# A change to a kernel

A Trainium2 kernel in raw Bass. Each change is traced through the code before it is run; then its result is given, and at the end why.

## The inputs

From the reference program:

~~~python
kernel_name = 'mk_gnn_preln_d2_gnn_r32_c0e4cc'
~~~

The reference program's inputs, by name, type and shape:

~~~text
x: float32 [3125, 256]
src: int32 [53125]
dst: int32 [53125]
edge_type_16: int32 [53125]
L0_gnn_U: float32 [4, 256, 16]
L0_gnn_Dmat: float32 [256, 256]
L0_gnn_head_w: float32 [4]
L1_gnn_relvectors: float32 [16, 256]
L1_gnn_w_ih: float32 [768, 256]
L1_gnn_w_hh: float32 [768, 256]
L1_gnn_b_ih: float32 [768]
L1_gnn_b_hh: float32 [768]
~~~

## The kernel

This version passes the check below. Parts that the changes do not touch are left out, as marked.

~~~python
import concourse.bass as bass
from concourse import mybir
from contextlib import ExitStack
FRONT = 192
PAD_NODE = 1 << 20
WINDOW = 125
TILES = 18
BIG = 1.0e30
HALO_EDGES = 128
def gnn_kernel(nc, x, edges, U, Dmat, head_w, rel, w_ih, w_hh, b_ih, b_hh, out):
    fp32, int32, bf16 = mybir.dt.float32, mybir.dt.int32, mybir.dt.bfloat16
    ALU, ACT = mybir.AluOpType, mybir.ActivationFunctionType
    AXX = mybir.AxisListType.X
    N, D = x.shape
    K, _, R = U.shape
    KR = K * R
    RELS = rel.shape[0]
    G3 = w_ih.shape[0]
    W, C = WINDOW, TILES
    NW = N // W
    SPAN = C * 128
    EP = edges.shape[1]
    E = EP - FRONT - SPAN - 256
    EF = E // W
    CH = D // 128
    HALO = 3 * HALO_EDGES + 2
    BLOCKS = -(-E // SPAN)
    CHUNKS = [(0, 8), (8, 16), (16, 18)]
    CHUNKS2 = [(0, 8), (8, 16), (16, 18)]
    PAIRS = NW // 2
    EPS, THRESH = 1e-5, 0.5 * 0.1
    assert N == NW * W and NW % 4 == 1 and BLOCKS <= NW and E == EF * W and C == CHUNKS[-1][1]
    ctx = ExitStack()
    with ctx:
        def sb(name, shape, dt=fp32):
            return ctx.enter_context(nc.sbuf_tensor(name, shape, dt))
        def sem(name):
            return ctx.enter_context(nc.semaphore(name))
        zu_table = nc.dram_tensor("zu_table", [N, KR], fp32, kind="Internal").ap()
        h2_table = nc.dram_tensor("h2_table", [N, D], fp32, kind="Internal").ap()
        logit_table = nc.dram_tensor("logit_table", [K, BLOCKS * SPAN], fp32, kind="Internal").ap()
        most_table = nc.dram_tensor("most_table", [N, K], fp32, kind="Internal").ap()
# ... lines 43 to 45 left out
        cnt_rows = sb("cnt_rows", [KR + RELS + 1, N])
        src_col = sb("src_col", [128, NW, C], int32)
        dst_col = sb("dst_col", [128, NW, C])
        kind_col = sb("kind_col", [128, NW, C])
# ... lines 50 to 60 left out
        UV = sb("UV", [KR, D])
        VV = sb("VV", [128, CH, D])
        shared = sb("shared", [128, 2 * C * D])
        SH = shared[:, :]
        def part(p, at, n, dt=fp32):
            v = SH[0:p, at:at + n]
            return v if dt == fp32 else v.bitcast(dt)
        rows_i = part(3 * C, 0, NW * 128, int32)
        rows_f = part(3 * C, NW * 128, NW * 128)
# ... lines 70 to 74 left out
        ohT = part(W, 2 * SPAN, SPAN // 2).bitcast(bf16)
        zs = [part(128, 3 * SPAN + h * C * KR, C * KR) for h in range(2)]
        assert 3 * SPAN + 2 * C * KR <= 2 * C * D
        any_dst_row, any_row, any_mask, any_masked = (part(W, n * SPAN, SPAN, dt) for n, dt in
# ... lines 79 to 81 left out
        any_near = part(128, 2 * BLOCKS * C, BLOCKS * C)
        hg = [part(128, h * C * D, C * D).rearrange("p (j d) -> p j d", j=C) for h in range(2)]
        setup = sb("setup", [128, 3536])
        def carve(region, p, sizes):
            at, views = 0, []
            for q, size in zip(p, sizes):
                n = size if isinstance(size, int) else size[0] * size[1]
                v = region[0:q, at:at + n]
                views.append(v if isinstance(size, int) else v.rearrange("p (a b) -> p a b", a=size[0]))
                at += n
            return views
# ... lines 93 to 95 left out
        SUMS = KR + K + RELS
        layer = sb("layer", [128, 3440])
        zu3 = sb("zu3", [W, 3, KR], bf16)
        rest = sb("rest", [W, 2, KR])
        prod, V, cut = carve(layer, (128, 128, K * C), (C * KR, (C, SUMS), (2, HALO)))
        cntT, h2T, redT, rz, nn, dd, outs = carve(layer, (KR + RELS + 1, 128, 128, W, W, W, W),
                                                  ((2, W), CH * W, CH * W, (2, 2 * D), D, D, (2, D)))
        cnt = sb("cnt", [W, NW])
# ... lines 104 to 133 left out
        most_e = sb("most_e", [128, C * K])
        sidx = sb("sidx", [128, 2, C], int32)
        L = sb("L", [128, C + 2, K])
        runs = sb("runs", [K * C, 2, 256])
# ... lines 138 to 147 left out
        banks = [ctx.enter_context(nc.psum_tensor(f"bank{i}", [128, 512], fp32)) for i in range(8)]
        def ps(i, p, a, b):
            return banks[i][0:p, a:b]
# ... lines 151 to 167 left out
        p_relw = sem("p_relw")
        g_zs = [[sem(f"g_zs{h}{c}") for c in range(3)] for h in range(2)]
        g_h = [[sem(f"g_h{h}{c}") for c in range(4)] for h in range(2)]
        c_pool = sem("c_pool")
        c_ident = sem("c_ident")
# ... lines 173 to 202 left out
        l_dense = sem("l_dense")
        hrow_made = sem("hrow_made")
        hrow_turned = sem("hrow_turned")
        hTw_kept = sem("hTw_kept")
        p_wT = sem("p_wT")
        a_wT = sem("a_wT")
        v_bias = sem("v_bias")
        oht_made = sem("oht_made")
        oh_made = sem("oh_made")
        zu3_made = sem("zu3_made")
        ohk_made = sem("ohk_made")
        cut_raw = sem("cut_raw")
        cut_made = sem("cut_made")
        zd_made = [sem(f"zd_made{c}") for c in range(3)]
        means_made = sem("means_made")
        turned_made = sem("turned_made")
        cnt_kept = sem("cnt_kept")
        prod_made = sem("prod_made")
        L_made = sem("L_made")
        LT_made = sem("LT_made")
        runs_made = sem("runs_made")
        segmax_made = sem("segmax_made")
        mT_made = sem("mT_made")
        dif_made = sem("dif_made")
        P_made = sem("P_made")
        V_made = sem("V_made")
        agg_made = sem("agg_made")
        den_made = sem("den_made")
        meansT_made = sem("meansT_made")
        grad_made = sem("grad_made")
        x1_made = sem("x1_made")
        stat_made = sem("stat_made")
        var_made = sem("var_made")
        ln_made = sem("ln_made")
        rsw_made = sem("rsw_made")
        h2_made = sem("h2_made")
        sidx_made = sem("sidx_made")
        oh2_made = sem("oh2_made")
        red_made = sem("red_made")
        red_kept = sem("red_kept")
        h2T_made = sem("h2T_made")
        h2T_kept = sem("h2T_kept")
        cntT_kept = sem("cntT_kept")
        gates_made = sem("gates_made")
        rz_made = sem("rz_made")
        nn_pre = sem("nn_pre")
        nn_made = sem("nn_made")
        mix = sem("mix")
        out_made = sem("out_made")
        any_in = sem("any_in")
        any_cast = sem("any_cast")
        any_zero = sem("any_zero")
        any_idx = sem("any_idx")
        any_g = sem("any_g")
        any_prod = sem("any_prod")
        any_L_made = sem("any_L_made")
        any_L_out = sem("any_L_out")
        l_any_dst = sem("l_any_dst")
        l_any_row = sem("l_any_row")
        any_masks = sem("any_masks")
        any_tops = sem("any_tops")
        any_most_made = sem("any_most_made")
        any_row_used = sem("any_row_used")
        any_most_out = sem("any_most_out")
        any_dif = sem("any_dif")
        any_P = sem("any_P")
        any_V = sem("any_V")
        any_ohk = sem("any_ohk")
        any_oh = sem("any_oh")
        any_agg_made = sem("any_agg_made")
        any_agg_kept = sem("any_agg_kept")
        any_red_made = sem("any_red_made")
        any_red_kept = sem("any_red_kept")
        CREDIT = 2
        FREE = 1
        SPLIT = 6
        GRP = 512 // (3 * C)
        GROUPS = [(a, min(a + GRP, NW)) for a in range(0, NW, GRP)]
        WC = G3 // 128
        block = ctx.enter_context(nc.Block())
        def flat(t3, t, n):
            f = t3.rearrange("p a b -> p (a b)") if len(t3.shape) == 3 else t3
            return f[:, bass.ds(t * n, n)]
        def windows(eng, body):
            with eng.Fori(0, PAIRS) as i:
                body(2 * i, i, 0)
                body(2 * i + 1, i, 1)
            body(NW - 1, PAIRS, 0)
        def load_rows(eng, a, b, loaded):
            with eng.Fori(a, b) as t:
                first = eng.value_load(starts[0:1, bass.ds(t, 1)], min_val=0, max_val=E)
                rows = edges[0, bass.ds(first + FRONT, SPAN)]
                eng.dma_start(rows_i[:, bass.ds(t * 128, 128)],
                              bass.AP(edges.tensor, rows.offset, [[EP, 3], [128, C], [1, 128]])).then_inc(loaded, 16)
        def overlapped(eng, step):
            step(0, 0, 0, True, False)
            with eng.Fori(0, PAIRS - 1) as i:
                step(2 * i + 1, i, 1, False, False)
                step(2 * i + 2, i + 1, 0, False, False)
            step(NW - 2, PAIRS - 1, 1, False, False)
            step(NW - 1, PAIRS, 0, False, True)
        def way(eng, windowed, by_blocks):
            eng.wait_ge(flag_ready, 1)
            eng.nop(nofuse=True)
            unsuited = eng.value_load(general[0:1, 0:1], min_val=0, max_val=1)
            with eng.If(unsuited < 1):
                windowed()
            with eng.Else():
                by_blocks()
        @block.sync
        def _(sp):
            for off, to, loaded in ((0, dcur, l_dst), (1, dnext, l_next), (HALO_EDGES + 1, dfar, l_next)):
                sp.dma_start(to, edges[1, FRONT + off:FRONT + off + E].rearrange("(p f) -> p f", p=W)).then_inc(loaded, 16)
            for i in range(5):
                a, b = i * NW // 5, (i + 1) * NW // 5
# ... lines 318 to 324 left out
            def load_window(t, h):
                first = sp.value_load(starts[0:1, bass.ds(t, 1)], min_val=0, max_val=E)
                one = edges[1, bass.ds(first + FRONT, SPAN)]
                sp.dma_start(dst_bc[h], bass.AP(edges.tensor, one.offset, [[0, W], [1, SPAN]])).then_inc(l_bc[h], 16)
                hal = edges[1, bass.ds(first + FRONT - 129, (C - 1) * 128 + HALO)]
                sp.dma_start(halo_i[:, h, :], bass.AP(edges.tensor, hal.offset,
                                                      [[128, C], [0, K], [1, HALO]])).then_inc(l_halo[h], 16)
            for i in range(5):
                a, b = i * NW // 5, (i + 1) * NW // 5
                sp.wait_ge(v_zu, b + CREDIT)
                sp.dma_start(zu_table[a * W:b * W, :].rearrange("(t p) d -> p t d", p=W), zus[:, a:b, :]).then_inc(st_zu, 16)
            def load_gru():
                sp.wait_ge(v_head, 6)
                for n, w in enumerate((w_ih, w_hh)):
                    sp.dma_start(wrow[:, n * WC:(n + 1) * WC, :], w.rearrange("(c p) d -> p c d", p=128)).then_inc(l_gru, 16)
                    sp.dma_start(brow[:, n, :], (b_ih, b_hh)[n].rearrange("(a d) -> a d", a=1)).then_inc(l_gru, 16)
                sp.dma_start(rels[:, :], rel).then_inc(l_gru, 16)
            def store_h2(t, h):
                sp.wait_ge(h2_made, t + 1)
                sp.dma_start(h2_table[bass.ds(t * W, W), :], h2s[:, h, :]).then_inc(st_h2, 16)
                sp.wait_ge(st_h2, 16 * (t + 1))
                sp.sem_inc(h2s_free, 1)
            def prefetch(t, h):
                sp.wait_ge(oht_made, t + 1)
                sp.wait_ge(cut_raw, t + 1)
                load_window(t + 2, h)
                store_h2(t, h)
            def load_h2(t, h):
                sp.dma_start(h2s[:, h, :], h2_table[bass.ds(t * W, W), :]).then_inc(l_h2[h], 16)
            def out_window(t, h):
                sp.wait_ge(out_made, t + 1)
                sp.dma_start(out[bass.ds(t * W, W), :], outs[:, h, :]).then_inc(st_out, 16)
                sp.wait_ge(st_out, 16 * (t + 1))
                sp.sem_inc(outs_free, 1)
            def turn(t, h):
                out_window(t, h)
                load_h2(t + 2, h)
            def place_relations():
                sp.wait_ge(v_bias, 3)
                sp.wait_ge(a_relw, 2)
                sp.dma_start(relw[KR:KR + RELS, :], relw_low[:, :]).then_inc(l_bias, 16)
                sp.dma_start(relw[KR + RELS:KR + RELS + 1, :], bfull[:, :]).then_inc(l_bias, 16)
            def second_layer():
                load_h2(0, 0)
                load_h2(1, 1)
                with sp.Fori(0, PAIRS - 1) as i:
                    turn(2 * i, 0)
                    turn(2 * i + 1, 1)
                turn(NW - 3, 0)
                out_window(NW - 2, 1)
                out_window(NW - 1, 0)
                sp.wait_ge(st_out, 16 * NW)
            def windowed():
                load_window(0, 0)
                load_window(1, 1)
                load_gru()
                with sp.Fori(0, PAIRS - 1) as i:
                    prefetch(2 * i, 0)
                    prefetch(2 * i + 1, 1)
                prefetch(NW - 3, 0)
                store_h2(NW - 2, 1)
                store_h2(NW - 1, 0)
                place_relations()
                second_layer()
            def by_blocks():
                load_gru()
                place_relations()
                for n, to in enumerate((src_col[:, 0:BLOCKS, :], any_dst_i, any_kind_i)):
                    sp.dma_start(to, edges[n, FRONT:FRONT + BLOCKS * SPAN].rearrange(
                        "(q p j) -> p q j", p=128, j=C)).then_inc(any_in, 16)
                with sp.Fori(0, BLOCKS) as q:
# ... lines 396 to 401 left out
                    one = edges[1, bass.ds(q * SPAN + FRONT, SPAN)]
                    sp.dma_start(any_dst_row, bass.AP(edges.tensor, one.offset, [[0, W], [1, SPAN]])).then_inc(l_any_dst, 16)
                    for k in range(K):
                        if k:
                            sp.wait_ge(any_row_used, q * K + k + FREE)
                        one = logit_table[k, bass.ds(q * SPAN, SPAN)]
                        sp.dma_start(any_row, bass.AP(logit_table.tensor, one.offset, [[0, W], [1, SPAN]])).then_inc(l_any_row, 16)
                sp.wait_ge(any_most_made, BLOCKS * K * NW + FREE)
                sp.dma_start(most_table.rearrange("(t p) k -> p t k", p=W), any_most[:, :, :]).then_inc(any_most_out, 16)
                with sp.Fori(0, PAIRS) as i:
                    store_h2(2 * i, 0)
                    store_h2(2 * i + 1, 1)
                store_h2(NW - 1, 0)
                second_layer()
            load_rows(sp, *GROUPS[2], l_rows[2])
            sp.wait_ge(a_col, 9)
            way(sp, windowed, by_blocks)
        @block.gpsimd
        def _(pool):
            nc.gpsimd.iota(win_first[:, :], pattern=[[W, NW]], base=0, channel_multiplier=0,
                           allow_small_or_imprecise_dtypes=True).then_inc(c_first, 1)
            nc.gpsimd.memset(ident[:, :], 0.0).then_inc(c_pool, 1)
            nc.gpsimd.iota(iota_w[:, :], pattern=[[1, 128]], base=0, channel_multiplier=0,
                           allow_small_or_imprecise_dtypes=True).then_inc(c_const, 1)
            nc.gpsimd.iota(iota_p[:, :], pattern=[[0, 1]], base=0, channel_multiplier=1,
                           allow_small_or_imprecise_dtypes=True).then_inc(c_const, 1)
            nc.gpsimd.iota(node_id[:, :], pattern=[[W, NW]], base=0, channel_multiplier=1,
                           allow_small_or_imprecise_dtypes=True).then_inc(c_const, 1)
            nc.gpsimd.memset(ones[:, :], 1.0).then_inc(c_const, 1)
            nc.gpsimd.memset(eps_col[:, :], EPS).then_inc(c_const, 1)
            nc.gpsimd.memset(cnt_rows[:, :], 1.0).then_inc(c_const, 1)
            nc.gpsimd.memset(relw_low[:, :], 0.0).then_inc(c_const, 1)
            nc.gpsimd.memset(L[:, :, :], -BIG).then_inc(c_const, 1)
            pool.wait_ge(c_pool, 1)
            nc.gpsimd.affine_select(out=ident[:, :], in_=ident[:, :], compare_op=ALU.not_equal, fill=1.0,
                                    base=0, pattern=[[-1, 128]], channel_multiplier=1).then_inc(c_ident, 1)
            def gather(t, i, h, table, to, width, done, layer):
                if layer == 0:
                    pool.wait_ge(V_made, t + 1)
                else:
                    pool.wait_ge(red_made, t + 1)
                pool.nop(nofuse=True)
                nc.gpsimd.tensor_copy(sidx[:, h, :], flat(src_col[:, :, :], t, C)).then_inc(sidx_made, 1)
                pool.wait_ge(sidx_made, layer * NW + t + 1)
                pool.nop(nofuse=True)
                for c, (a, b) in enumerate((CHUNKS, CHUNKS2)[layer]):
                    for j in range(a, b):
                        nc.gpsimd.indirect_dma_start(
                            out=to(h, j), out_offset=None, in_=table,
                            in_offset=bass.IndirectOffsetOnAxis(ap=sidx[:, h, j:j + 1], axis=0),
                        ).then_inc(done[h][c], 16)
            def windowed():
                pool.wait_ge(a_col, 1)
                pool.wait_ge(st_zu, 16 * 5)
                windows(pool, lambda t, i, h: gather(
                    t, i, h, zu_table, lambda h, j: zs[h][:, j * KR:(j + 1) * KR], KR, g_zs, 0))
                pool.wait_ge(st_h2, 16 * NW)
                windows(pool, lambda t, i, h: gather(
                    t, i, h, h2_table, lambda h, j: hg[h][:, j, :], D, g_h, 1))
            def block_gather(q, n, index, table, to):
                nc.gpsimd.tensor_copy(sidx[:, n % 2, :], index[:, bass.ds(q * C, C)]).then_inc(any_idx, 1)
                def rows():
                    for j in range(C):
                        nc.gpsimd.indirect_dma_start(
                            out=to(j), out_offset=None, in_=table,
                            in_offset=bass.IndirectOffsetOnAxis(ap=sidx[:, n % 2, j:j + 1], axis=0),
                        ).then_inc(any_g, 16)
                return rows
            def by_blocks():
                sources = src_col[:, :, :].rearrange("p q j -> p (q j)")
                pool.wait_ge(st_zu, 16 * 5)
                pool.wait_ge(any_in, 48)
                pool.wait_ge(any_cast, 4)
                with pool.Fori(0, BLOCKS) as q:
                    pool.wait_ge(any_L_made, q + FREE)
                    pool.nop(nofuse=True)
                    a = block_gather(q, 0, sources, zu_table, lambda j: zs[0][:, j * KR:(j + 1) * KR])
                    b = block_gather(q, 1, any_near_i, zu_table, lambda j: zs[1][:, j * KR:(j + 1) * KR])
                    pool.wait_ge(any_idx, 2 * q + 2)
                    pool.nop(nofuse=True)
                    a()
                    b()
                pool.wait_ge(any_most_out, 16)
                with pool.Fori(0, BLOCKS) as q:
                    pool.wait_ge(any_agg_made, q * NW + FREE)
                    pool.nop(nofuse=True)
                    a = block_gather(q, 0, sources, zu_table, lambda j: zs[0][:, j * KR:(j + 1) * KR])
                    b = block_gather(q, 1, any_near_i, most_table, lambda j: most_e[:, j * K:(j + 1) * K])
                    pool.wait_ge(any_idx, 2 * BLOCKS + 2 * q + 2)
                    pool.nop(nofuse=True)
                    a()
                    b()
                pool.wait_ge(st_h2, 16 * NW)
                with pool.Fori(0, BLOCKS) as q:
                    pool.wait_ge(any_red_made, q * NW + FREE)
                    pool.nop(nofuse=True)
                    a = block_gather(q, 0, sources, h2_table, lambda j: hg[0][:, j, :])
                    pool.wait_ge(any_idx, 4 * BLOCKS + q + 1)
                    pool.nop(nofuse=True)
                    a()
            pool.wait_ge(starts_ready, 1)
# ... lines 503 to 505 left out
        def _(dve):
            dve.sem_inc(V_made, CREDIT)
            dve.sem_inc(v_zu, CREDIT)
            dve.wait_ge(c_first, 1)
            nc.vector.tensor_scalar(half_below[:, :], win_first[0:W, :], -0.5, None, ALU.add).then_inc(v_half, 1)
# ... lines 511 to 538 left out
            def turn_h(t, h):
                dve.wait_ge(p_hT, t + 1 + CREDIT)
                nc.vector.tensor_copy(hTs[:, h, :], ps(h, 128, 0, CH * W)).then_inc(v_hT, 1)
            def project(t, h, ahead=True):
                if ahead:
                    turn_h(t + 1, 1 - h)
                dve.wait_ge(p_zub, t + 1)
                dve.nop(nofuse=True)
                nc.vector.tensor_copy(flat(zus[:, :, :], t, KR), ps(2 + h, W, 0, KR)).then_inc(v_zu, 1)
            turn_h(0, 0)
            with dve.Fori(0, PAIRS // 2) as i:
                for n in range(4):
                    project(4 * i + n, n % 2)
# ... lines 552 to 588 left out
            nc.vector.tensor_scalar(UV[:, :], ps(4, KR, 0, D), hst[:, 5:6], None, ALU.mult).then_inc(v_head, 1)
            def one_hots(t, h, layer):
                in0 = iota_w[:, 0:W].unsqueeze(1).broadcast_to([128, C, W])
                col = flat(dst_col[:, :, :], t, C).unsqueeze(2).broadcast_to([128, C, W])
                o = oh[:, h, :].rearrange("p (j w) -> p j w", j=C)
                nc.vector.scalar_tensor_tensor(o, in0, win_first[:, bass.ds(t, 1)], col, ALU.add,
                                               ALU.is_equal).then_inc((oh_made, oh2_made)[layer], 1)
            def target_one_hots(t, i, h):
                dve.wait_ge(l_bc[h], 16 * (i + 1))
                nc.vector.tensor_scalar(ohT, dst_bc[h], node_id[0:W, bass.ds(t, 1)], None, ALU.is_equal).then_inc(oht_made, 1)
            def split_rows(t):
                zt = flat(zus[:, :, :], t, KR)
                nc.vector.tensor_copy(zu3[:, 0, :], zt).then_inc(zu3_made, 1)
                dve.wait_ge(zu3_made, 5 * t + 1)
                nc.vector.tensor_tensor(rest[:, 0, :], zt, zu3[:, 0, :], ALU.subtract).then_inc(zu3_made, 1)
                dve.wait_ge(zu3_made, 5 * t + 2)
                nc.vector.tensor_copy(zu3[:, 1, :], rest[:, 0, :]).then_inc(zu3_made, 1)
                dve.wait_ge(zu3_made, 5 * t + 3)
                nc.vector.tensor_tensor(rest[:, 1, :], rest[:, 0, :], zu3[:, 1, :], ALU.subtract).then_inc(zu3_made, 1)
                dve.wait_ge(zu3_made, 5 * t + 4)
                nc.vector.tensor_copy(zu3[:, 2, :], rest[:, 1, :]).then_inc(zu3_made, 1)
            def find_cuts(i, h):
                dve.wait_ge(l_halo[h], 16 * (i + 1))
                nc.vector.tensor_tensor(cut[:, h, 1:HALO], halo_i[:, h, 1:HALO], halo_i[:, h, 0:HALO - 1],
                                        ALU.not_equal).then_inc(cut_raw, 1)
            def relation_one_hots(t):
                kc = flat(kind_col[:, :, :], t, C).unsqueeze(2).broadcast_to([128, C, RELS])
                io = iota_w[:, 0:RELS].unsqueeze(1).broadcast_to([128, C, RELS])
                nc.vector.tensor_tensor(V[:, :, KR + K:SUMS], io, kc, ALU.is_equal).then_inc(ohk_made, 1)
            def logits(t, i, h, c):
                a, b = CHUNKS[c]
                dve.wait_ge(g_zs[h][c], 16 * (b - a) * (i + 1))
                dve.wait_ge(zd_made[c], t + 1)
                nc.vector.tensor_tensor(prod[:, a * KR:b * KR], zs[h][:, a * KR:b * KR], ps(c, 128, 0, (b - a) * KR),
                                        ALU.mult).then_inc(prod_made, 1)
                dve.wait_ge(prod_made, 3 * t + c + 1)
                nc.vector.tensor_reduce(L[:, 1 + a:1 + b, :],
                                        prod[:, a * KR:b * KR].rearrange("p (j k r) -> p j k r", k=K, r=R),
                                        AXX, ALU.add).then_inc(L_made, 1)
            def biases():
                dve.wait_ge(l_gru, 16 * 5)
                nc.vector.tensor_tensor(bfull[:, 0:2 * D], brow[:, 0, 0:2 * D], brow[:, 1, 0:2 * D], ALU.add).then_inc(v_bias, 1)
                nc.vector.tensor_copy(bfull[:, 2 * D:3 * D], brow[:, 0, 2 * D:3 * D]).then_inc(v_bias, 1)
                nc.vector.tensor_copy(bfull[:, 3 * D:4 * D], brow[:, 1, 2 * D:3 * D]).then_inc(v_bias, 1)
            def attend(t, i, h, first, last):
                logits(t, i, h, 0)
                if not first:
                    renew(t - 1)
                logits(t, i, h, 1)
                if not first:
                    shift(t - 1)
                logits(t, i, h, 2)
                dve.wait_ge(LT_made, t + 1)
                dve.wait_ge(cut_made, t + 1)
                nc.vector.tensor_tensor_scan(runs[:, 0, :], cutf[:, h, 1:2 * HALO_EDGES + 1], ps(3, K * C, 0, 256), -BIG,
                                             ALU.add, ALU.max).then_inc(runs_made, 1)
                nc.vector.tensor_tensor_scan(runs[:, 1, ::-1], cutf[:, h, HALO_EDGES + 2:HALO][:, ::-1],
                                             ps(3, K * C, 128, 384)[:, ::-1],
                                             -BIG, ALU.add, ALU.max).then_inc(runs_made, 1)
                dve.wait_ge(runs_made, 2 * t + 2)
                nc.vector.tensor_tensor(segmax[:, :], runs[:, 0, 128:256], runs[:, 1, 0:128], ALU.max).then_inc(segmax_made, 1)
                ahead = (t + 1, i + h, 1 - h)
                if not last:
                    target_one_hots(*ahead)
                dve.wait_ge(mT_made, t + 1)
                nc.vector.tensor_tensor(dif[:, :], L[:, 1:C + 1, :].rearrange("p j k -> p (j k)"),
                                        ps(4, 128, 0, K * C), ALU.subtract).then_inc(dif_made, 1)
                if not last:
                    split_rows(t + 1)
                dve.wait_ge(P_made, t + 1)
                nc.vector.tensor_tensor(V[:, :, 0:KR].rearrange("p j (k r) -> p j k r", k=K),
                                        zs[h].rearrange("p (j k r) -> p j k r", k=K, r=R),
                                        V[:, :, KR:KR + K].unsqueeze(3).broadcast_to([128, C, K, R]),
                                        ALU.mult).then_inc(V_made, 1)
                if not last:
                    find_cuts(i + h, 1 - h)
                    one_hots(t + 1, 1 - h, 0)
                else:
                    biases()
                dve.wait_ge(agg_made, t + 1)
                weigh(t, ps(5, W, 0, SUMS))
                if not last:
                    relation_one_hots(t + 1)
                keep_means(t)
            def weigh(t, sums):
                nc.vector.tensor_scalar(den[:, 0, :], sums[:, KR:KR + K], 1e-16, None, ALU.add).then_inc(den_made, 1)
                dve.wait_ge(den_made, 2 * t + 1)
                nc.vector.reciprocal(den[:, 1, :], den[:, 0, :]).then_inc(den_made, 1)
                dve.wait_ge(den_made, 2 * t + 2)
                nc.vector.tensor_tensor(means[:, 0:KR].rearrange("p (k r) -> p k r", k=K),
                                        sums[:, 0:KR].rearrange("p (k r) -> p k r", k=K),
                                        den[:, 1, :].unsqueeze(2).broadcast_to([W, K, R]), ALU.mult).then_inc(means_made, 1)
                nc.vector.tensor_copy(means[:, KR:KR + RELS], sums[:, KR + K:SUMS]).then_inc(means_made, 1)
            def keep_means(t):
                dve.wait_ge(turned_made, t + 1)
                dve.wait_ge(cnt_kept, t + 1)
                nc.vector.tensor_copy(meansT[:, :], ps(4, KR + RELS, 0, W)).then_inc(meansT_made, 1)
            def renew(t):
                dve.wait_ge(grad_made, t + 1)
                nc.vector.tensor_scalar(tmp[:, :], ps(6, W, 0, D), THRESH, 0.0, ALU.subtract, ALU.max).then_inc(x1_made, 1)
                dve.wait_ge(x1_made, 2 * t + 1)
                xt = flat(xs[:, :, :], t, D)
                nc.vector.tensor_tensor(xt, xt, tmp[:, :], ALU.add).then_inc(x1_made, 1)
                dve.wait_ge(x1_made, 2 * t + 2)
                dve.nop(nofuse=True)
                nc.vector.bn_stats(stat[:, :], xt).then_inc(stat_made, 1)
                dve.wait_ge(stat_made, t + 1)
                dve.nop(nofuse=True)
                nc.vector.bn_aggr(mvw[:, :], stat[:, :]).then_inc(var_made, 1)
            def shift(t):
                dve.wait_ge(ln_made, 2 * t + 2)
                nc.vector.scalar_tensor_tensor(rsw[:, 2:3], mvw[:, 0:1], -1.0, rsw[:, 1:2], ALU.mult, ALU.mult).then_inc(rsw_made, 1)
            def gru(t, i, h, ahead):
                if ahead:
                    dve.wait_ge(red_made, t + CREDIT)
                    one_hots(t + 1, 1 - h, 1)
                mix_gates(t, h)
            def mix_gates(t, h):
                gate = (5, 3)[h]
                dve.wait_ge(rz_made, t + 1)
                nc.vector.tensor_tensor(nn[:, :], rz[:, h, 0:D], ps(gate, W, D, 2 * D), ALU.mult).then_inc(nn_pre, 1)
                dve.wait_ge(nn_pre, 2 * t + 1)
                nc.vector.tensor_tensor(nn[:, :], nn[:, :], ps(gate, W, 0, D), ALU.add).then_inc(nn_pre, 1)
                dve.wait_ge(nn_made, t + 1)
                nc.vector.tensor_tensor(dd[:, :], h2s[:, h, :], nn[:, :], ALU.subtract).then_inc(mix, 1)
                dve.wait_ge(mix, 3 * t + 1)
                nc.vector.tensor_tensor(dd[:, :], dd[:, :], rz[:, h, D:2 * D], ALU.mult).then_inc(mix, 1)
                dve.wait_ge(mix, 3 * t + 2)
                nc.vector.tensor_tensor(dd[:, :], dd[:, :], nn[:, :], ALU.add).then_inc(mix, 1)
                dve.wait_ge(mix, 3 * t + 3)
                dve.wait_ge(outs_free, t + 1)
                nc.vector.tensor_tensor(outs[:, h, :], dd[:, :], flat(xs[:, :, :], t, D), ALU.add).then_inc(out_made, 1)
            def windowed():
                target_one_hots(0, 0, 0)
                split_rows(0)
                find_cuts(0, 0)
                one_hots(0, 0, 0)
                relation_one_hots(0)
                overlapped(dve, attend)
                renew(NW - 1)
                shift(NW - 1)
                one_hots(0, 0, 1)
                with dve.Fori(0, PAIRS) as i:
                    gru(2 * i, i, 0, True)
                    gru(2 * i + 1, i, 1, True)
                gru(NW - 1, PAIRS, 0, False)
            def block_one_hots(q, t):
                in0 = iota_w[:, 0:W].unsqueeze(1).broadcast_to([128, C, W])
                col = flat(dst_col[:, :, :], q, C).unsqueeze(2).broadcast_to([128, C, W])
                nc.vector.scalar_tensor_tensor(oh[:, 0, :].rearrange("p (j w) -> p j w", j=C), in0,
                                               win_first[:, bass.ds(t, 1)], col, ALU.add, ALU.is_equal).then_inc(any_oh, 1)
            def by_blocks():
# ... lines 741 to 754 left out
                with dve.Fori(0, BLOCKS) as q:
                    dve.wait_ge(any_g, 16 * 2 * C * (q + 1))
                    nc.vector.tensor_tensor(prod[:, :], zs[0], zs[1], ALU.mult).then_inc(any_prod, 1)
                    dve.wait_ge(any_prod, q + 1)
                    nc.vector.tensor_reduce(any_L[:, bass.ds(q * K * C, K * C)].rearrange("p (k j) -> p j k", k=K),
# ... lines 760 to 762 left out
                with dve.Fori(0, BLOCKS) as q:
                    dve.wait_ge(l_any_dst, 16 * (q + 1))
                    for k in range(K):
                        dve.wait_ge(l_any_row, 16 * (q * K + k + 1))
                        dve.nop(nofuse=True)
                        with dve.Fori(0, NW) as t:
                            n = (q * K + k) * NW + t
# ... lines 770 to 777 left out
                            dve.wait_ge(any_most_made, n + FREE)
                            dve.nop(nofuse=True)
                            most = any_most[:, :, :].rearrange("p t k -> p (t k)")[:, bass.ds(t * K + k, 1)]
                            nc.vector.tensor_tensor(most, most, any_top[:, :], ALU.max).then_inc(any_most_made, 1)
                        dve.sem_inc(any_row_used, 1)
                with dve.Fori(0, BLOCKS) as q:
                    dve.wait_ge(any_g, 16 * 2 * C * (q + 1 + BLOCKS))
                    dve.nop(nofuse=True)
                    nc.vector.tensor_tensor(dif[:, :].rearrange("p (k j) -> p k j", k=K),
                                            any_L[:, bass.ds(q * K * C, K * C)].rearrange("p (k j) -> p k j", k=K),
# ... lines 788 to 791 left out
                    nc.vector.tensor_tensor(V[:, :, 0:KR].rearrange("p j (k r) -> p j k r", k=K),
                                            zs[0].rearrange("p (j k r) -> p j k r", k=K, r=R),
                                            V[:, :, KR:KR + K].unsqueeze(3).broadcast_to([128, C, K, R]),
                                            ALU.mult).then_inc(any_V, 1)
                    kc = flat(kind_col[:, :, :], q, C).unsqueeze(2).broadcast_to([128, C, RELS])
                    io = iota_w[:, 0:RELS].unsqueeze(1).broadcast_to([128, C, RELS])
                    nc.vector.tensor_tensor(V[:, :, KR + K:SUMS], io, kc, ALU.is_equal).then_inc(any_ohk, 1)
                    dve.nop(nofuse=True)
                    with dve.Fori(0, NW) as t:
                        n = q * NW + t
                        dve.wait_ge(any_agg_made, n + FREE)
                        dve.nop(nofuse=True)
                        block_one_hots(q, t)
                        dve.wait_ge(any_agg_made, n + 1 + FREE)
                        dve.wait_ge(any_agg_kept, n + FREE)
                        dve.nop(nofuse=True)
                        a = any_agg[:, bass.ds(t * SUMS, SUMS)]
                        nc.vector.tensor_tensor(a, a, ps(5, W, 0, SUMS), ALU.add).then_inc(any_agg_kept, 1)
                dve.wait_ge(any_agg_kept, BLOCKS * NW + FREE)
                def finish(t, i, h):
                    weigh(t, any_agg[:, bass.ds(t * SUMS, SUMS)])
                    keep_means(t)
                    renew(t)
                    shift(t)
# ... lines 816 to 820 left out
                with dve.Fori(0, BLOCKS) as q:
                    dve.nop(nofuse=True)
                    with dve.Fori(0, NW) as t:
                        n = q * NW + t
                        dve.wait_ge(any_red_made, n + FREE)
                        dve.nop(nofuse=True)
                        block_one_hots(q, t)
                        dve.wait_ge(any_red_made, n + 1 + FREE)
                        dve.wait_ge(any_red_kept, CH * n + FREE)
                        dve.nop(nofuse=True)
                        for c in range(CH):
                            a = any_red[:, bass.ds(t * W + c * N, W)]
                            nc.vector.tensor_tensor(a, a, ps(c, 128, 0, W), ALU.add).then_inc(any_red_kept, 1)
                windows(dve, lambda t, i, h: mix_gates(t, h))
            dve.sem_inc(outs_free, CREDIT)
            dve.wait_ge(c_const, 8)
            dve.wait_ge(a_col, 9)
            way(dve, windowed, by_blocks)
        @block.scalar
        def _(act):
# ... lines 841 to 859 left out
            def normalise(t, h):
                act.wait_ge(p_hT, t + 1)
                act.nop(nofuse=True)
                nc.scalar.activation(hn[:, h, :], flat(xs[:, :, :], t, D), ACT.Relu, bias=nmr[:, bass.ds(t, 1)],
                                     scale=rstd[:, bass.ds(t, 1)]).then_inc(a_hn, 1)
            with act.Fori(0, PAIRS // 2) as i:
                for n in range(4):
                    normalise(4 * i + n, n % 2)
            normalise(NW - 1, 0)
            def keep_columns(g):
                a, b = GROUPS[g]
                act.wait_ge(p_col, g + 1)
                v = ps(5 + g, 128, 0, (b - a) * 3 * C).rearrange("p (t n j) -> p t n j", n=3, j=C)
                for n, to in enumerate((src_col, dst_col, kind_col)):
                    nc.scalar.activation(to[:, a:b, :], v[:, :, n, :], ACT.Copy).then_inc(a_col, 1)
            a, b = GROUPS[0]
            act.wait_ge(l_rows[0], 16 * b)
# ... lines 877 to 883 left out
            def keep_weights(groups=range(8)):
                for g in groups:
                    n, c, half = g // 4, g // 2 % 2, g % 2
                    act.wait_ge(p_wT, g + 1)
                    to = (wihT, whhT)[n]
                    nc.scalar.activation(to[:, c, half * G3 // 2:(half + 1) * G3 // 2], ps((7, 3)[g % 2], 128, 0, G3 // 2),
                                         ACT.Copy).then_inc(a_wT, 1)
            def keep_relations():
                act.wait_ge(p_relT, 1)
                nc.scalar.activation(relT[:, :], ps(5, 128, 0, CH * RELS), ACT.Copy).then_inc(a_relT, 1)
                act.wait_ge(p_relw, 1)
                nc.scalar.activation(relw_low[:, 0:2 * D], ps(7, RELS, 0, 2 * D), ACT.Copy).then_inc(a_relw, 1)
                nc.scalar.activation(relw_low[:, 2 * D:3 * D], ps(4, RELS, 0, D), ACT.Copy).then_inc(a_relw, 1)
            act.sem_inc(h2s_free, CREDIT)
            act.sem_inc(cnt_kept, 1)
            def cuts(t, h):
                act.wait_ge(cut_raw, t + 1)
                nc.scalar.activation(cutf[:, h, 1:HALO], cut[:, h, 1:HALO], ACT.Copy, scale=-BIG).then_inc(cut_made, 1)
            def attend(t, i, h, first, last):
                if last:
                    keep_weights(range(0, 2))
                if not first:
                    normalise_rows(t - 1, 1 - h)
                keep_turned(t)
                act.wait_ge(dif_made, t + 1)
                nc.scalar.activation(V[:, :, KR:KR + K], dif[:, :].rearrange("p (j k) -> p j k", k=K), ACT.Exp,
                                     scale=float(R) ** -0.5).then_inc(P_made, 1)
                if not last:
                    cuts(t + 1, 1 - h)
                else:
                    keep_weights(range(2, 8))
                keep_counts(t)
                if not last:
                    dense_row(t + 1)
            def dense_row(t):
                if not (isinstance(t, int) and t == 0):
                    act.wait_ge(hrow_turned, t)
                    act.nop(nofuse=True)
                nc.scalar.activation(hrow, flat(xs[:, :, :], t, D), ACT.Relu, bias=nmr[:, bass.ds(t, 1)],
                                     scale=rstd[:, bass.ds(t, 1)]).then_inc(hrow_made, 1)
            def keep_turned(t):
                act.wait_ge(hrow_turned, t + 1)
                nc.scalar.activation(hTw, ps(5, 128, 0, CH * W), ACT.Copy).then_inc(hTw_kept, 1)
            def keep_counts(t):
                act.wait_ge(meansT_made, t + 1)
                act.nop(nofuse=True)
                nc.scalar.activation(cnt_rows[KR:KR + RELS, bass.ds(t * W, W)], meansT[KR:KR + RELS, :],
                                     ACT.Copy).then_inc(cnt_kept, 1)
            def normalise_rows(t, h):
                act.wait_ge(var_made, t + 1)
                nc.scalar.activation(rsw[:, 0:1], mvw[:, 1:2], ACT.Ln, bias=eps_col[0:W, :]).then_inc(ln_made, 1)
                act.wait_ge(ln_made, 2 * t + 1)
                nc.scalar.activation(rsw[:, 1:2], rsw[:, 0:1], ACT.Exp, scale=-0.5).then_inc(ln_made, 1)
                act.wait_ge(h2s_free, t + 1)
                act.wait_ge(rsw_made, t + 1)
                act.nop(nofuse=True)
                nc.scalar.activation(h2s[:, h, :], flat(xs[:, :, :], t, D), ACT.Relu, bias=rsw[:, 2:3],
                                     scale=rsw[:, 1:2]).then_inc(h2_made, 1)
            def gru(t, i, h):
                update(t, h, [ps(c, 128, 0, W) for c in range(CH)])
            def update(t, h, sums):
                nc.scalar.activation(cntT[KR:, h, :], cnt_rows[KR:, bass.ds(t * W, W)], ACT.Copy).then_inc(cntT_kept, 1)
                act.wait_ge(h2T_made, t + 1)
                nc.scalar.activation(h2T[:, :], ps(6, 128, 0, CH * W), ACT.Copy).then_inc(h2T_kept, 1)
                act.wait_ge(red_made, t + 1 + CREDIT)
                act.nop(nofuse=True)
                for c in range(CH):
                    nc.scalar.activation(redT[:, c * W:(c + 1) * W], sums[c], ACT.Copy).then_inc(red_kept, 1)
                act.wait_ge(gates_made, t + 1)
                nc.scalar.activation(rz[:, h, :], ps((4, 2)[h], W, 0, 2 * D), ACT.Sigmoid).then_inc(rz_made, 1)
                act.wait_ge(nn_pre, 2 * t + 2)
                nc.scalar.activation(nn[:, :], nn[:, :], ACT.Tanh).then_inc(nn_made, 1)
            def windowed():
                cuts(0, 0)
                dense_row(0)
                overlapped(act, attend)
                normalise_rows(NW - 1, 0)
                keep_relations()
                act.wait_ge(cnt_kept, NW + 1)
                windows(act, gru)
# ... lines 964 to 971 left out
                def finish(t, i, h):
                    keep_turned(t)
                    keep_counts(t)
                    normalise_rows(t, h)
# ... lines 976 to 987 left out
        def _(pe):
# ... lines 989 to 1004 left out
            def turn_h(t, h):
                pe.wait_ge(a_hn, t + 1)
                for c in range(CH):
                    last = tr(ps(h, 128, c * W, (c + 1) * W), hn[:, h, c * 128:(c + 1) * 128], ident[0:W, 0:W])
                last.then_inc(p_hT, 1)
            def project(t, h, ahead=True):
                if ahead:
                    turn_h(t + 1, 1 - h)
                pe.wait_ge(v_hT, t + 1)
                pe.wait_ge(v_zu, t + 1)
                for c in range(CH):
                    last = mm(ps(2 + h, W, 0, KR), hTs[:, h, c * W:(c + 1) * W], Us[:, c, :],
                              start=c == 0, stop=c == CH - 1)
                last.then_inc(p_zub, 1)
# ... lines 1019 to 1023 left out
            def turn_rows_of_edges(g):
                a, b = GROUPS[g]
                for t in range(a, b):
                    last = tr(ps(5 + g, 128, (t - a) * 3 * C, (t - a + 1) * 3 * C), rows_f[:, t * 128:(t + 1) * 128],
                              ident[0:3 * C, 0:3 * C])
                last.then_inc(p_col, 1)
            pe.wait_ge(a_rowf, 1)
            pe.wait_ge(v_chk, 4)
            turn_rows_of_edges(0)
            pe.wait_ge(v_zu, NW + CREDIT)
            pe.wait_ge(v_gd, 1)
            for a in range(CH):
# ... lines 1036 to 1046 left out
            def turn_weights(groups=range(8)):
                pe.wait_ge(l_gru, 16 * 5)
                for g in groups:
                    n, c, half = g // 4, g // 2 % 2, g % 2
                    if g >= 2:
                        pe.wait_ge(a_wT, g - 1)
                    for m in range(WC // 2):
                        last = tr(ps((7, 3)[g % 2], 128, m * 128, (m + 1) * 128),
                                  wrow[:, n * WC + half * WC // 2 + m, c * 128:(c + 1) * 128], ident[:, :])
                    last.then_inc(p_wT, 1)
            def relation_products():
                for c in range(CH):
                    last = tr(ps(5, 128, c * RELS, (c + 1) * RELS), rels[:, c * 128:(c + 1) * 128], ident[0:RELS, 0:RELS])
                last.then_inc(p_relT, 1)
                pe.wait_ge(a_relT, 1)
                pe.wait_ge(a_wT, 8)
                for b, lo, hi in ((7, 0, 2 * D), (4, 2 * D, 3 * D)):
                    for c in range(CH):
                        last = mm(ps(b, RELS, 0, hi - lo), relT[:, c * RELS:(c + 1) * RELS], wihT[:, c, lo:hi],
                                  start=c == 0, stop=c == CH - 1)
                last.then_inc(p_relw, 1)
                pe.wait_ge(a_relw, 2)
            def target_rows(t):
                pe.wait_ge(oht_made, t + 1)
                pe.wait_ge(zu3_made, 5 * t + 5)
                for c, (a, b) in enumerate(CHUNKS):
                    for j in range(a, b):
                        for m in range(3):
                            last = mm(ps(c, 128, (j - a) * KR, (j - a + 1) * KR), ohT[:, j * 128:(j + 1) * 128],
                                      zu3[:, m, :], start=m == 0, stop=m == 2)
                    last.then_inc(zd_made[c], 1)
            def attend(t, h, ahead):
# ... lines 1079 to 1094 left out
                pe.wait_ge(ohk_made, t + 1)
                pe.wait_ge(V_made, t + 1 + CREDIT)
                for j in range(C):
                    last = mm(ps(5, W, 0, SUMS), oh[:, h, j * W:(j + 1) * W], V[:, j, :], start=j == 0, stop=j == C - 1)
                last.then_inc(agg_made, 1)
                step_rows(t)
            def turn_row(t):
                pe.wait_ge(hrow_made, t + 1)
                for c in range(CH):
                    last = tr(ps(5, 128, c * W, (c + 1) * W), hrow[:, c * 128:(c + 1) * 128], ident[0:W, 0:W])
                last.then_inc(hrow_turned, 1)
            def dense_part(t):
                pe.wait_ge(hTw_kept, t + 1)
                for c in range(CH):
                    mm(ps(6, W, 0, D), hTw[:, c * W:(c + 1) * W], VV[:, c, :], start=c == 0, stop=False)
            def step_rows(t):
                pe.wait_ge(means_made, 2 * t + 2)
                tr(ps(4, KR + RELS, 0, W), means[:, :], ident[0:W, 0:W]).then_inc(turned_made, 1)
                pe.wait_ge(meansT_made, t + 1)
                mm(ps(6, W, 0, D), meansT[0:KR, :], UV[:, :], start=False, stop=True).then_inc(grad_made, 1)
            pe.sem_inc(red_made, CREDIT)
            def gru(t, i, h):
                own_first = isinstance(t, int)
                turn_rows(t, i, h)
                pe.wait_ge(oh2_made, t + 1)
                for q, (a, b) in enumerate(CHUNKS2):
                    if q == (0 if own_first else 1):
                        own_gates(t, h)
                    pe.wait_ge(g_h[h][q], 16 * (b - a) * (i + 1))
                    for j in range(a, b):
                        for c in range(CH):
                            last = mm(ps(c, 128, 0, W), hg[h][:, j, c * 128:(c + 1) * 128], oh[:, h, j * W:(j + 1) * W],
                                      start=j == 0, stop=j == C - 1)
                last.then_inc(red_made, 1)
                gates(t, h)
            def turn_rows(t, i, h):
                pe.wait_ge(l_h2[h], 16 * (i + 1))
                for c in range(CH):
                    last = tr(ps(6, 128, c * W, (c + 1) * W), h2s[:, h, c * 128:(c + 1) * 128], ident[0:W, 0:W])
                last.then_inc(h2T_made, 1)
            def own_gates(t, h):
                rzb, nb = ((4, 5), (2, 3))[h]
                pe.wait_ge(cntT_kept, t + 1)
                mm(ps(rzb, W, 0, 2 * D), cntT[KR:, h, :], relw[KR:, 0:2 * D], start=True, stop=False)
                mm(ps(nb, W, 0, 2 * D), cntT[KR:, h, :], relw[KR:, 2 * D:4 * D], start=True, stop=False)
                pe.wait_ge(h2T_kept, t + 1)
                for c in range(CH):
                    mm(ps(rzb, W, 0, 2 * D), h2T[:, c * W:(c + 1) * W], whhT[:, c, 0:2 * D], start=False, stop=False)
                    mm(ps(nb, W, D, 2 * D), h2T[:, c * W:(c + 1) * W], whhT[:, c, 2 * D:3 * D], start=False, stop=False)
            def gates(t, h):
                rzb, nb = ((4, 5), (2, 3))[h]
                pe.wait_ge(red_kept, 2 * t + 2)
                for c in range(CH):
                    mm(ps(rzb, W, 0, 2 * D), redT[:, c * W:(c + 1) * W], wihT[:, c, 0:2 * D], start=False, stop=c == CH - 1)
                    last = mm(ps(nb, W, 0, D), redT[:, c * W:(c + 1) * W], wihT[:, c, 2 * D:3 * D], start=False, stop=c == CH - 1)
                last.then_inc(gates_made, 1)
            def windowed():
                target_rows(0)
                with pe.Fori(0, PAIRS) as i:
                    attend(2 * i, 0, True)
                    attend(2 * i + 1, 1, True)
                attend(NW - 1, 0, False)
                relation_products()
                pe.wait_ge(l_bias, 32)
                windows(pe, gru)
            def block_gru(t, i, h):
                turn_rows(t, i, h)
                own_gates(t, h)
                pe.sem_inc(red_made, 1)
                gates(t, h)
# ... lines 1165 to 1181 left out
                def finish(t, i, h):
                    turn_row(t)
                    dense_part(t)
                    step_rows(t)
# ... lines 1186 to 1202 left out
def kernel(**inputs):
# ... lines 1204 to 1212 left out
    for name, before, after in (("src", 0, 0), ("dst", -1, PAD_NODE), ("edge_type_16", 0, 0)):
# ... lines 1214 to 1216 left out
    for name in names:
        a = _np.stack(rows) if name == "edges" else _np.ascontiguousarray(inputs[name])
        arrays[f"in_{name}"] = a
        args.append(nc.dram_tensor(f"in_{name}", a.shape, _mybir.dt.from_np(a.dtype), kind="ExternalInput").ap())
    shape = inputs["x"].shape
    args.append(nc.dram_tensor("out_dram", shape, _mybir.dt.float32, kind="ExternalOutput").ap())
# ... lines 1223 to 1225 left out
~~~

## The check

Each version is built for the chip and then run in the instruction-level simulator with its race detector on. The run must end, and the outputs must be finite and agree with the reference within bounds. A version can fail by a data race, a semaphore race, a deadlock, NaN or inf, wrong values, a read of memory that it has not written, or a refusal by the build. The simulator fills memory that was never written with NaN and refuses most reads of bytes that still belong to an earlier tile.

## Change 1, to the kernel above

~~~diff
--- before.py
+++ after.py
@@ -435,13 +435,7 @@
             pool.wait_ge(c_pool, 1)
             nc.gpsimd.affine_select(out=ident[:, :], in_=ident[:, :], compare_op=ALU.not_equal, fill=1.0,
                                     base=0, pattern=[[-1, 128]], channel_multiplier=1).then_inc(c_ident, 1)
-            def gather(t, i, h, table, to, width, done, layer):
-                if layer == 0:
-                    pool.wait_ge(V_made, t + 1)
-                else:
-                    pool.wait_ge(red_made, t + 1)
-                pool.nop(nofuse=True)
-                nc.gpsimd.tensor_copy(sidx[:, h, :], flat(src_col[:, :, :], t, C)).then_inc(sidx_made, 1)
+            def gather(t, h, table, to, done, layer):
                 pool.wait_ge(sidx_made, layer * NW + t + 1)
                 pool.nop(nofuse=True)
                 for c, (a, b) in enumerate((CHUNKS, CHUNKS2)[layer]):
@@ -452,12 +446,14 @@
                         ).then_inc(done[h][c], 16)
             def windowed():
                 pool.wait_ge(a_col, 1)
+                for h in range(2):
+                    nc.gpsimd.tensor_copy(sidx[:, h, :], src_col[:, h, :]).then_inc(sidx_made, 1)
                 pool.wait_ge(st_zu, 16 * 5)
                 windows(pool, lambda t, i, h: gather(
-                    t, i, h, zu_table, lambda h, j: zs[h][:, j * KR:(j + 1) * KR], KR, g_zs, 0))
+                    t, h, zu_table, lambda h, j: zs[h][:, j * KR:(j + 1) * KR], g_zs, 0))
                 pool.wait_ge(st_h2, 16 * NW)
                 windows(pool, lambda t, i, h: gather(
-                    t, i, h, h2_table, lambda h, j: hg[h][:, j, :], D, g_h, 1))
+                    t, h, h2_table, lambda h, j: hg[h][:, j, :], g_h, 1))
             def block_gather(q, n, index, table, to):
                 nc.gpsimd.tensor_copy(sidx[:, n % 2, :], index[:, bass.ds(q * C, C)]).then_inc(any_idx, 1)
                 def rows():
@@ -625,6 +621,9 @@
                 nc.vector.tensor_reduce(L[:, 1 + a:1 + b, :],
                                         prod[:, a * KR:b * KR].rearrange("p (j k r) -> p j k r", k=K, r=R),
                                         AXX, ALU.add).then_inc(L_made, 1)
+            def sources(t, h):
+                dve.nop(nofuse=True)
+                nc.vector.tensor_copy(sidx[:, h, :], flat(src_col[:, :, :], t, C)).then_inc(sidx_made, 1)
             def biases():
                 dve.wait_ge(l_gru, 16 * 5)
                 nc.vector.tensor_tensor(bfull[:, 0:2 * D], brow[:, 0, 0:2 * D], brow[:, 1, 0:2 * D], ALU.add).then_inc(v_bias, 1)
@@ -660,6 +659,12 @@
                                         zs[h].rearrange("p (j k r) -> p j k r", k=K, r=R),
                                         V[:, :, KR:KR + K].unsqueeze(3).broadcast_to([128, C, K, R]),
                                         ALU.mult).then_inc(V_made, 1)
+                if last:
+                    dve.wait_ge(V_made, NW + CREDIT)
+                    sources(0, 0)
+                elif not (isinstance(t, int) and t == NW - 2):
+                    dve.wait_ge(V_made, t + 1 + CREDIT)
+                    sources(t + 2, h)
                 if not last:
                     find_cuts(i + h, 1 - h)
                     one_hots(t + 1, 1 - h, 0)
@@ -701,6 +706,7 @@
             def gru(t, i, h, ahead):
                 if ahead:
                     dve.wait_ge(red_made, t + CREDIT)
+                    sources(t + 1, 1 - h)
                     one_hots(t + 1, 1 - h, 1)
                 mix_gates(t, h)
             def mix_gates(t, h):
~~~

### Trace

1. The hunks, in order.
 - Pool `gather`: drops the `V_made`/`red_made` wait and the Pool `tensor_copy` into `sidx`. The `sidx_made` wait at `layer * NW + t + 1` stays.
 - Pool `windowed`: adds two copies `src_col[:, h, :]` to `sidx[:, h, :]`, each incrementing `sidx_made`, and calls the shorter signature.
 - DVE: new `sources(t, h)`, a nop, a copy into `sidx`, and an increment of `sidx_made`.
 - DVE `attend`: after the `V_made` product, `sources(t + 2, h)`, or `sources(0, 0)` on the last window.
 - DVE `gru`: `sources(t + 1, 1 - h)` after the `red_made` wait.

2. Legality and shapes. `sidx` is `[128, 2, C]` int32 and `src_col` is `[128, NW, C]` int32, so each copy is `[128, 18]` to `[128, 18]` in SBUF. VectorE converts through fp32, exact below 2^24 by the Trainium skill's VectorE page. The indices are row numbers of an N-row table. The assertions give three groups of nine windows at most, so N is at most 27 * 125 and the values are exact. No space is added.

3. Are the source bytes written before they are read? Pool reads windows 0 and 1 after `a_col >= 1`. `keep_columns` copies `src_col` first in each group, and group 0 covers windows 0 to 8. DVE runs `dve.wait_ge(a_col, 9)` before `way`, so every window's columns are there.

4. Counting layer 0. Pool brings `sidx_made` to 2. Gather 0 waits for 1 and gather 1 for 2. DVE `attend(0)` adds window 2 (count 3), and gather 2 waits for 3. A middle step `attend(t)` makes the count t + 3, which is what gather t + 2 asks. The dynamic loop of `overlapped` ends at `2 * i + 2` with i = PAIRS - 2, so t = NW - 3, which supplies window NW - 1 and count NW. Then `step(NW - 2, ...)` has a Python int and is skipped. The last step adds `sources(0, 0)`, making NW + 1.

5. Counting layer 1. Gather 0 waits for NW + 1, which is met. `gru(t)` with `ahead` brings it to NW + t + 2, which gather t + 1 waits for. The final `gru(NW - 1, PAIRS, 0, False)` adds none. The total is 2 * NW. Slots: t + 2 has the parity of t, hence `h`, and t + 1 has parity `1 - h`. They match.

6. Can DVE overwrite an index row while a gather still reads it? For window t, `logits` waits on all three `g_zs[h][c]` counts, 16 * 8, 16 * 8 and 16 * 2 times i + 1. Those are all 18 gathers of slot h, and full counts mean the data has landed. Only then does `sources(t + 2, h)` write. In `last`, slot 0 was read by gather NW - 1, also fully awaited. In layer 1 `sources(t + 1, 1 - h)` follows `red_made >= t + 2`. With credit 2 that is window t - 1's reduction done, and it consumed `g_h[1 - h]` in full. For t = 0 the slot-1 reader was layer 0's gather NW - 2, consumed in `attend(NW - 2)`. Closed.

7. Does gather t + 2 still wait until `zs[h]` is free, now that its own wait is gone? `dve.wait_ge(V_made, t + 1 + CREDIT)` stands before `sources(t + 2, h)`, so the product that last reads `zs[h]` is complete. The earlier `prod` reads are complete through `prod_made`. The old threshold for gather t + 2 was t + 3, the same number. Layer 1's old threshold for gather t + 1 was `red_made >= t + 2`, again the same. Its first gather still follows `st_h2 >= 16 * NW`, reached after all layer 0 windows, so `hg` over `shared` is no less guarded.

8. Could the first gathers land in `shared` too early? Their old `V_made >= 1` and `>= 2` were satisfied by `dve.sem_inc(V_made, CREDIT)`, DVE's first action. The real guard is `st_zu >= 16 * 5` and the Pool waits before `way`, partly left out (lines 503 to 505), which the diff leaves in place.

9. Is `sidx_made`, now fed by two engines, ambiguous? Pool's two copies precede gather 0, and gather 0 waits only for 1. DVE's first increment needs gather 0's data. Could it arrive before copy 1's increment, so that count 2 is copy 0 plus DVE? Copy 1 precedes gather 0's DMA instructions on the Pool queue, which is FIFO. The GPSIMD page warns that each core starts the next instruction once its own share is done, so the strict proof that all eight cores have finished copy 1 is missing on paper. Between them lie the `st_zu` wait, a whole gather, and the DVE and PE work of window 0. Whether the detector demands a wait here the Trainium skill does not say. This remains the one residual risk.

10. Later increments. DVE's increment for window t + 2 needs gather t done. It may precede Pool's wait for t + 2, but that wait's own increment came earlier on the same DVE queue. So gather t + 1 cannot be released by the wrong copy.

11. Deadlock? In layer 0, `sources(t + 2)` needs only window t's product and its own completion. Gather t + 1 was released one step earlier. In layer 1, `gru(t)` waits for the reduction of t - 1, whose gather was released in `gru(t - 2)`, or in `attend` and `gru(0)` for the first two. `mix_gates(t)` needs PE's gates for t, whose gather was released in `gru(t - 1)`. PE's `attend` is partly left out, but it gains no wait. No cycle.

12. Same-engine neighbours. `sources` reads `src_col` and writes `sidx`, which no nearby DVE instruction touches. `by_blocks` uses `any_idx`, not `sidx_made`, and runs instead of `windowed`.

13. Weighing. Counts, parities and buffer reuse close with the same thresholds as before. The riskiest new access is DVE's write of `sidx[:, h, :]` beside gathers that read it. It is closed by `dve.wait_ge(g_zs[h][c], 16 * (b - a) * (i + 1))` and in layer 1 by `dve.wait_ge(red_made, t + CREDIT)`. A semaphore race on the initial pair of Pool copies is possible but not established. The forecast is a pass.

Verdict before the run: it passes the check (chance of passing: 75 in 100).

### Result

The version failed with a semaphore race.

~~~text
SemaphoreRace: DVE (I-1671) increments semaphore 211:sidx_made from 2 to 3 and is not ordered after Pool (I-721)'s wait for it >= 2, which can be met by Pool (I-651) (incremented it to 2) and also by this update: on hardware the wait may pass after either.
~~~

## Trying a fix

Step 9 found it: Pool I-651 is copy 1, raising `sidx_made` to 2, and I-721 is gather 1's wait. DVE I-1671 is `sources(2, 0)`'s increment. Waiting for both copies before gather 0 orders that increment, which needs gather 0's data, after copy 1's.

~~~diff
--- before.py
+++ after.py
@@ -449,4 +449,5 @@
                 for h in range(2):
                     nc.gpsimd.tensor_copy(sidx[:, h, :], src_col[:, h, :]).then_inc(sidx_made, 1)
+                pool.wait_ge(sidx_made, 2)
                 pool.wait_ge(st_zu, 16 * 5)
                 windows(pool, lambda t, i, h: gather(
~~~

Pool now observes count 2 before any gather, and DVE's first increment needs gather 0's data. It is therefore ordered after both increments that I-721's wait counts. Later increments all come from DVE in queue order. The wait needs only Pool's own two copies, so it adds no cycle, and no count or space changes. A second fault hidden behind this one, at the change of layer or in a left-out line, is the remaining risk; it looks small. Chance of passing: 90 in 100.

The patched version passed the check.

The pass confirms that ordering DVE's update to 3 behind both Pool copies removes the race; the patched version was not run on a chip. It cures the fault and keeps index preparation on DVE from window 2 on, as in change 1. It gives up gather 0 starting before the second copy completes. A `dve.wait_ge(sidx_made, 2)` before the first `sources` call would, by the same rule, also serve; it was not run.

## Why change 1 failed

For a wait for at least a count, an increment that it did not count is safe when ordered after the wait, or after the increments that the wait counted. Before the change Pool's `gather` copied, incremented and waited in one program order, so each increment followed the previous window's wait. That order left with the copy.

Harm on a chip would need the second copy unfinished when DVE adds, so that gather 1 starts on an unwritten index row. Much work lies between, but no printed wait of the failing version excludes it.

The trace in hindsight. Step 9 asked the right question and found that nothing proves copy 1 finished before DVE's first increment. Step 13 then called the race "possible but not established" and forecast a pass. A missing proof of order was the finding itself; the work lying between the two events makes the bad order unlikely without excluding it.

Step 2 credits the bound of 27 windows to the assertions, which do not set it. It follows from the nine windows in a group of `GROUPS` and from `ps(5 + g, ...)`, which has only banks 5 to 7. The conclusion that the row numbers stay exact is unaffected.

Step 10 holds. For later windows the increment that a wait counts and the next increment come from the same DVE queue, in order. The change of layer is covered likewise: `sources(1, 1)` may add before Pool waits for NW + 1, but it follows `sources(0, 0)` on DVE. Only the handover from Pool's copies to DVE lacked such an order, and the patched version supplies it with one wait.

To carry over. When a producer moves to another engine and works several slots ahead, check that each increment is ordered after every earlier wait it could meet, or after the increments which that wait counts. Data from slot 0 does not prove that slot 1's first copy is complete; where two engines feed one count and a wait counts only the first engine's increments, order the second engine's first increment after the first engine's increments, or after the waits that count them.
